# A change to a kernel

A Trainium2 kernel in raw Bass. Each change is traced through the code before it is run; then its result is given, and at the end why.

## The inputs

From the reference program:

~~~python
kernel_name = 'mk_prb_d1_jaxref_r8_b3a478'
_drawn_inputs = setup_inputs
def setup_inputs(seed: int=0):
    np.random.seed(seed)
    _w = jnp.asarray
    def _L0_attn_setup():
        import jax, jax.numpy as jnp
        import numpy as np
        B, N, D_MODEL, H, D_HEAD = (1, 256, 128, 16, 64)
        A0, A1, LIM = (1.0, 1.0, 1.0)
        def _fastmax_causal_p1(q, k, v):
            qn = jnp.max(jnp.linalg.norm(q, axis=-1), axis=-1)[..., None, None]
            kn = jnp.max(jnp.linalg.norm(k, axis=-1), axis=-1)[..., None, None]
            q = LIM * q / qn
            k = LIM * k / kn
            n = q.shape[2]
            kv = jnp.cumsum(k[..., :, None] * v[..., None, :], axis=2)
            num = A0 * jnp.cumsum(v, axis=2) + A1 * jnp.einsum('bhnd,bhnde->bhne', q, kv)
            ksum = jnp.cumsum(k, axis=2)
            den = A0 * jnp.arange(1, n + 1, dtype=q.dtype) + A1 * jnp.einsum('bhnd,bhnd->bhn', q, ksum)
            return num / den[..., None]
        key = jax.random.key(seed)
        ks = jax.random.split(key, 6)
        s = 1.0 / np.sqrt(D_MODEL).astype(np.float32)
        return {'X': jax.random.normal(ks[0], (B, N, D_MODEL), jnp.float32), 'Wq': jax.random.normal(ks[1], (H * D_HEAD, D_MODEL), jnp.float32) * s, 'Wk': jax.random.normal(ks[2], (H * D_HEAD, D_MODEL), jnp.float32) * s, 'Wv': jax.random.normal(ks[3], (H * D_HEAD, D_MODEL), jnp.float32) * s, 'Wo': jax.random.normal(ks[4], (D_MODEL, H * D_HEAD), jnp.float32) * s, 'bo': jnp.zeros((D_MODEL,), jnp.float32)}
    _L0_attn_in = _L0_attn_setup()
    def _L0_ffn_setup():
        import jax, jax.numpy as jnp
        import numpy as np
        NUM_EXPERTS = 8
        TOP_K = 2
        B, T, D, F = (4, 256, 128, 352)
        key = jax.random.key(seed)
        ks = jax.random.split(key, 5)
        return {'x': jax.random.normal(ks[0], (B, T, D), dtype=jnp.float32), 'router_w': jax.random.normal(ks[1], (D, NUM_EXPERTS), dtype=jnp.float32) * 0.02, 'gate_proj': jax.random.normal(ks[2], (NUM_EXPERTS, D, F), dtype=jnp.float32) * 0.02, 'up_proj': jax.random.normal(ks[3], (NUM_EXPERTS, D, F), dtype=jnp.float32) * 0.02, 'down_proj': jax.random.normal(ks[4], (NUM_EXPERTS, F, D), dtype=jnp.float32) * 0.02}
    _L0_ffn_in = _L0_ffn_setup()
    _d = {'L0_attn_X': _L0_attn_in['X'], 'L0_attn_Wq': _L0_attn_in['Wq'], 'L0_attn_Wk': _L0_attn_in['Wk'], 'L0_attn_Wv': _L0_attn_in['Wv'], 'L0_attn_Wo': _L0_attn_in['Wo'], 'L0_attn_bo': _L0_attn_in['bo'], 'L0_ffn_router_w': _L0_ffn_in['router_w'], 'L0_ffn_gate_proj': _L0_ffn_in['gate_proj'], 'L0_ffn_up_proj': _L0_ffn_in['up_proj'], 'L0_ffn_down_proj': _L0_ffn_in['down_proj']}
    _x0 = _d['L0_attn_X']
    _d['L0_attn_X'] = jax.random.normal(jax.random.fold_in(jax.random.key(seed), 1), (8, 1024, 128), dtype=_x0.dtype)
    del _x0
    return _d
def setup_inputs(seed=0):
    import zlib
    import numpy as np
    out = dict(_drawn_inputs(seed))
    spreads = {'L0_attn_bo': (0.0, 0.42)}
    factors = {'L0_ffn_router_w': 8.0,
     'L0_ffn_gate_proj': 8.0,
     'L0_ffn_up_proj': 8.0,
     'L0_ffn_down_proj': 8.0,
     'L0_attn_Wq': 8.0,
     'L0_attn_Wk': 8.0}
    for name, (base, spread) in spreads.items():
        noise = np.random.default_rng([zlib.crc32(name.encode()), seed]).standard_normal(out[name].shape)
        drawn = base * np.exp(spread * noise) if base else spread * noise
        out[name] = jnp.asarray(drawn.astype(out[name].dtype))
    for name, factor in factors.items():
        out[name] = (out[name] * factor).astype(out[name].dtype)
    return out
~~~

## The kernel

This version passes the check below. Parts that the changes do not touch are left out, as marked.

~~~python
import numpy as np
import concourse.bass as bass
from concourse import mybir
from contextlib import ExitStack
B, N, D = 8, 1024, 128
H, DH = 16, 64
E, F = 8, 352
P = 128
C = B * N // P
CB = N // P
HP = H // 2
NCP = CB // 2
SUB = 2 * CB
V1 = DH + 1
K2 = 2
TILES = K2 * C + E
# ... lines 17 to 19 left out
ROW = D + 4
DST, WGT = D, D + 1
# ... lines 22 to 26 left out
XR = 2 * CB
NB = 8
EPS = 1e-5
def build(nc, x, wkq, wv, wo, bo, rw, gate_up_w, down_head, down_tail, out):
# ... lines 31 to 36 left out
    with ctx:
# ... lines 38 to 46 left out
        xa = place("xa", [P, C, D])
        ident = place("ident", [P, P])
        WoT = place("WoT", [P, HP, D])
        bob = place("bob", [P, D])
        causal = place("causal", [P, DH])
        before, ones = place("before", [P, P], bf16, 2), place("ones", [P, P], bf16, 2)
# ... lines 53 to 73 left out
        m1, m2, mm, wtop = place("m1", [P, CB]), place("m2", [P, CB]), place("mm", [P, CB]), place("wtop", [P, K2, CB])
# ... lines 75 to 80 left out
        cq, R = place("cq", [P, 2]), place("R", [P, 4, 2])
        cvec = place("cvec", [P, HP])
        cntf = place("cntf", [P, 2])
        VC = place("VC", [P, HP, V1], bf16, 2)
# ... lines 85 to 94 left out
        qs = place("qs", [P, NCP, HP, 2 * P])
# ... lines 96 to 98 left out
        A = place("A", [P, 2, 2, HP, DH])
# ... lines 100 to 109 left out
        gu = place("gu", [P, E, 2, F])
# ... lines 111 to 123 left out
        guh = place("guh", [P, E, 2, F], f32r)
        at[0] = shared
        ge = place("ge", [P, TILES + 2, E])
        iot = place("iot", [P, TILES + 2])
# ... lines 128 to 131 left out
        gul = place("gul", [P, E, 2, F], f32r)
        at[0] = shared + 4 * 2 * P * HP * NCP
        blank2 = place("blank2", [P, E, ROW])
# ... lines 135 to 149 left out
        bank = [ctx.enter_context(nc.psum_tensor(f"bank{n}", [P, 512], f32)) for n in range(NB)]
        sems = {}
        def sem(name):
            sems[name] = ctx.enter_context(nc.semaphore(name))
            return sems[name]
        phase = sem("phase")
        s_pass = sem("s_pass")
        x_in, w_in = [sem(f"x_in{n}") for n in range(B)], [sem(f"w_in{n}") for n in range(5)]
        s_pool, s_const, s_late = sem("s_pool"), sem("s_const"), sem("s_late")
        s_chain, s_bs, s_stat, s_sqrt, s_rs = sem("s_chain"), sem("s_bs"), sem("s_stat"), sem("s_sqrt"), sem("s_rs")
        s_wh, s_wl, s_wvh, s_wvl = sem("s_wh"), sem("s_wl"), sem("s_wvh"), sem("s_wvl")
        z_tail, z_out = sem("z_tail"), sem("z_out")
        n_xn = sem("n_xn")
        a_x, a_l, a_f, a_n, a_vc, a_c, a_r, a_KT, a_S, a_D, a_I, a_N, a_V, a_T, a_O = (
            sem(f"a_{n}") for n in ("x", "l", "f", "n", "vc", "c", "r", "KT", "S", "D", "I", "N", "V", "T", "O"))
        e_xh, e_xs, e_L, e_f, e_sq, e_mx, e_xsr, e_vcf, e_vc, e_R, e_c, e_rk, e_kn, e_A, e_st, e_rd, e_num, e_v, e_nT, e_y = (
# ... lines 166 to 172 stand in the diff
        f_w, f_wh, f_wl = sem("f_w"), sem("f_wh"), sem("f_wl")
        f_dn, f_dz = sem("f_dn"), sem("f_dz")
        f_xt, f_sc = [sem(f"f_xt{n}") for n in range(RT)], [sem(f"f_sc{n}") for n in range(RT)]
        f_xT, f_xTh, f_xTl, f_wd, f_wi, f_g, f_u, f_sl, f_act, f_aT, f_aTc, f_y, f_yt = (
            sem(f"f_{n}") for n in
            ("xT", "xTh", "xTl", "wd", "wi", "g", "u", "sl", "act", "aT", "aTc", "y", "yt"))
        o_in, o_out = [sem(f"o_in{n}") for n in range(OB)], [sem(f"o_out{n}") for n in range(OB)]
        o_a, o_b = sem("o_a"), sem("o_b")
        f_ms, f_te = sem("f_ms"), sem("f_te")
# ... lines 182 to 191 left out
        def uses_x(G):
            return [("x", G)]
        def uses_logits(G):
            return [("l", G)]
        def uses_fills(G, qk):
            return [("f", G, 4 * qk + g) for g in range(4)]
        def uses_norm(G, qk):
            return [("n", G, qk)]
        def uses_KT(g):
            return [("KT", g, 0), ("KT", g, 1)]
        def uses_S(g):
            return [("S", g, 0), ("S", g, 1)]
        def uses_N(g):
            return [("N", g, hg, par) for hg in range(2) for par in range(2)]
        def uses_D(g):
            return [("D", g, t, hg) for hg in range(2) for t in range(1 if g % CB == CB - 1 else 2)]
        def uses_V(g):
            return [("V", g, 0), ("V", g, 1)]
        def uses_T(g):
            return [("T", g, 0), ("T", g, 1)]
# ... lines 212 to 218 stand in the diff
                    yield from uses_x(j + 2)
                if j > 0:
# ... lines 221 to 271 stand in the diff
            return bank[AT[job] % NB]
        def st_no(b, c, t, hg):
            return (4 * CB - 2) * b + 4 * c + 2 * t + hg + 1
        FREED = {
# ... lines 276 to 279 left out
            "VC": lambda b: (e_vcf, b + 1),
            "C": lambda b: (e_c, b + 1),
            "R": lambda b: (e_rk, b + 1),
            "KT": lambda g, par: (e_kn, 2 * g + par + 1),
            "S": lambda g, par: (e_A, 2 * g + par + 1),
            "D": lambda g, t, hg: (e_st, st_no(g // CB, g % CB, t, hg)),
            "N": lambda g, hg, par: (e_num, 4 * g + 2 * hg + par + 1),
# ... lines 287 to 340 left out
        def _(pool):
# ... lines 342 to 359 left out
            pool.iota(ord8[:], pattern=[[-1, E]], base=E, channel_multiplier=0,
                      allow_small_or_imprecise_dtypes=True).then_inc(s_late, 1)
            pool.iota(run[:], pattern=[[CAP, E]], base=0, channel_multiplier=0,
                      allow_small_or_imprecise_dtypes=True).then_inc(s_late, 1)
            pool.iota(iop[:], pattern=[[0, 1]], base=0, channel_multiplier=1,
                      allow_small_or_imprecise_dtypes=True).then_inc(s_late, 1)
            pool.iota(cntf[:, 0:1], pattern=[[0, 1]], base=0, channel_multiplier=DH,
                      allow_small_or_imprecise_dtypes=True).then_inc(s_late, 1)
            pool.iota(meta[:].rearrange("p (b c) k m -> p b c k m", b=B)[:, :, :, :, 0],
                      pattern=[[N, B], [1, CB], [B * N, K2]], base=0, channel_multiplier=CB,
                      allow_small_or_imprecise_dtypes=True).then_inc(s_late, 1)
            pool.memset(first[:, :, 0:1], 0.0).then_inc(s_late, 1)
            pool.iota(dump[:], pattern=[[P, RT]], base=K2 * B * N, channel_multiplier=1).then_inc(s_late, 1)
            pool.wait_ge(s_late, 9)
            for g in range(4):
                pool.affine_select(out=psel[:], in_=psel[:], compare_op=ALU.not_equal, fill=1.0, base=-32 * g,
                                   pattern=[[-1, 2], [0, DH]], channel_multiplier=1).then_inc(s_late, 1)
                pool.wait_ge(s_late, 10 + g)
            for n in range(6):
                pool.affine_select(out=sel[:], in_=sel[:], compare_op=ALU.not_equal, fill=1.0,
                                   base=-(DH * (n // 3) + SUB * (n % 3)), pattern=[[-1, SUB], [0, DH]],
                                   channel_multiplier=1).then_inc(s_late, 1)
                pool.wait_ge(s_late, 14 + n)
            for n in range(2):
                for r in range(RT):
                    if n > 0:
                        pool.wait_ge(f_sc[r], 16)
                    pool.indirect_dma_start(ys_d, bass.IndirectOffsetOnAxis(ap=dump[:, r:r + 1], axis=0),
# ... lines 388 to 397 stand in the diff
            def scatter(g, k):
                pool.indirect_dma_start(xs_d, bass.IndirectOffsetOnAxis(ap=slot[:, g, k:k + 1], axis=0),
                                        xn[:, g % XR, :], None).then_inc(c_out[k][g % 2], 16)
            def second(g):
                pool.wait_ge(c_out[0][g % 2], 16 * (g // 2 + 1))
                put_meta(g, 1)
                if g >= 2:
# ... lines 405 to 423 stand in the diff
                        second(g - 1)
                second(b * CB + CB - 1)
            last = (B - 1) * CB
            pool.wait_ge(a_N, 2 * (last + 1) + 2)
            pool.memset(blank2[:], 0.0).then_inc(s_blank, 1)
            pool.wait_ge(s_blank, 3)
            pool.iota(blank2[:, :, DST], pattern=[[P, E]], base=K2 * B * N, channel_multiplier=1,
                      allow_small_or_imprecise_dtypes=True).then_inc(s_blank, 1)
            pool.iota(iot[:], pattern=[[1, TILES + 2]], base=0, channel_multiplier=0,
                      allow_small_or_imprecise_dtypes=True).then_inc(s_blank, 1)
            pool.wait_ge(s_blank, 5)
            pool.wait_ge(r_pad, 1)
            for e in range(E):
                pool.indirect_dma_start(xs_d, bass.IndirectOffsetOnAxis(ap=pad[:, e:e + 1], axis=0),
                                        blank2[:, e, :], None).then_inc(z_out, 16)
            pool.wait_ge(a_V, 2 * C)
            pool.memset(dn[:, FT - 1], 0.0).then_inc(f_dz, 1)
            pool.wait_ge(z_out, 16 * E)
            for k in range(K2):
                for s in range(2):
                    pool.wait_ge(c_out[k][s], 16 * (C // 2))
# ... lines 445 to 448 left out
            with pool.Fori(0, TILES // RT) as i4:
# ... lines 450 to 468 left out
        def _(act):
            start_ahead(act, (f_xTh, 1), (f_sl, 1))
            start_ahead(act, (f_yt, 1), spare=2)
            def batch_root(b):
                act.wait_ge(s_stat, b + 1)
                act.activation(tr[:], tv[:], ACT.Sqrt).then_inc(s_sqrt, 1)
            def normalise(g):
                b = g // CB
                act.wait_ge(s_rs, b + 1)
                if b >= 2:
                    act.wait_ge(c_out[1][g % 2], 16 * ((g - XR) // 2 + 1))
                act.activation(xn[:, g % XR, 0:D], xa[:, g, :], ACT.Identity,
                               scale=rstd[:, g:g + 1], bias=nmr[:, g:g + 1]).then_inc(n_xn, 1)
            def x_hi(G):
                act.wait_ge(a_x, G + 1)
                act.activation(xTh[:, G % NCP].rearrange("p c (r i) -> p c r i", r=2),
                               pbank("x", G)[:, 0:2 * P].rearrange("p (c i) -> p c i", c=2).unsqueeze(2).broadcast_to([P, 2, 2, P]),
                               ACT.Copy).then_inc(e_xh, 1)
            def square(G, f):
                group = 2 * G + f // 4
                act.wait_ge(e_f, 8 * G + f + 1)
                if group > 0:
                    act.wait_ge(a_n, group)
                src = ks if f < 4 else qs
                act.activation(sq[:, f % 4], src[:, G % NCP, 2 * (f % 4):2 * (f % 4) + 2, :].rearrange("p h i -> p (h i)"),
                               ACT.Square).then_inc(e_sq, 1)
            def keys_out(g):
                act.wait_ge(a_KT, g + 1)
                for par in range(2):
                    act.activation(kn[:, par].rearrange("p h e -> p (h e)"), pbank("KT", g, par)[:], ACT.Copy).then_inc(e_kn, 1)
            def values_out(g):
                for par in range(2):
                    act.wait_ge(a_V, 2 * g + par + 1)
                    act.activation(vaug[:, g % 2, par, :, 0:DH], pbank("V", g, par)[:].rearrange("p (h e) -> p h e", e=DH),
                                   ACT.Copy).then_inc(e_v, 1)
            def heads_out(g):
                for h in range(2):
# ... lines 506 to 511 stand in the diff
            act.wait_ge(w_in[0], 16)
            for n in range(2):
                act.activation(Wh[:, 512 * n:512 * n + 512], wraw[:, 512 * n:512 * n + 512], ACT.Copy).then_inc(s_wh, 1)
            batch_root(0)
            for g in range(4):
                normalise(g)
            act.wait_ge(w_in[1], 16)
            for n in range(2, 4):
                act.activation(Wh[:, 512 * n:512 * n + 512], wraw[:, 512 * n:512 * n + 512], ACT.Copy).then_inc(s_wh, 1)
            act.wait_ge(w_in[2], 16)
            act.activation(rwh[:], rwf[:], ACT.Copy).then_inc(s_wh, 1)
            x_hi(0)
            x_hi(1)
            for g in range(4, CB):
                normalise(g)
# ... lines 527 to 582 stand in the diff
                act.wait_ge(f_xT, ev(1, i))
                act.wait_ge(f_u, ev(1, i - 2))
                act.activation(xtTh[:, s, :], bank[0][:, 0:P], ACT.Copy).then_inc(f_xTh, 1)
            def result(i, r, s, uses):
                act.wait_ge(f_y, ev(1, i))
                act.wait_ge(f_sc[r], 16 * uses)
                act.activation(yt[:, r, :], bank[6 + s][:, 0:D], ACT.Copy, scale=wd[:, r, 1:2]).then_inc(f_yt, 1)
            tile_hi(0, 0)
            with act.Fori(0, TILES // RT) as i4:
# ... lines 592 to 598 left out
            result(TILES - 2, RT - 2, 0, TILES // RT + 1)
# ... lines 600 to 607 left out
        def _(dve):
# ... lines 609 to 611 left out
            def link(ins):
                links[0] += 1
                ins.then_inc(s_chain, 1)
                dve.wait_ge(s_chain, links[0])
# ... lines 616 to 621 left out
            def chunk_stats(g):
                if g % CB == 0:
                    dve.wait_ge(x_in[g // CB], 16)
                dve.bn_stats(bns[:, g % CB, :], xa[:, g, :]).then_inc(s_bs, 1)
            def batch_stats(b):
                dve.wait_ge(s_bs, CB * (b + 1))
                for c in range(CB):
                    links[0] += 1
                    dve.bn_aggr(mv[:, c, :], bns[:, c, :]).then_inc(s_chain, 1)
                dve.wait_ge(s_chain, links[0])
                dve.tensor_scalar(tv[:], mv[:, :, 1], EPS, None, ALU.add).then_inc(s_stat, 1)
            def batch_scale(b):
                cs = slice(b * CB, (b + 1) * CB)
                dve.wait_ge(s_sqrt, b + 1)
                rsqrt(rstd[:, cs], tv[:], tr[:], tt[:])
                dve.scalar_tensor_tensor(nmr[:, cs], mv[:, :, 0], -1.0, rstd[:, cs], ALU.mult, ALU.mult).then_inc(s_rs, 1)
# ... lines 638 to 650 left out
            def copy_fill(G, f):
                dve.wait_ge(a_f, 8 * G + f + 1)
                dst = ks if f < 4 else qs
                dve.tensor_copy(dst[:, G % NCP, 2 * (f % 4):2 * (f % 4) + 2, :].rearrange("p h i -> p (h i)"),
                                pbank("f", G, f)[:]).then_inc(e_f, 1)
            def logits_out(G):
                j = G % NCP
                dve.wait_ge(a_l, G + 1)
                dve.tensor_copy(L[:, 2 * j:2 * j + 2, :].rearrange("p c e -> p (c e)"), pbank("l", G)[:, 0:2 * E]).then_inc(e_L, 1)
            def norm_max(G, qk):
                dve.wait_ge(a_n, 2 * G + qk + 1)
                dve.tensor_reduce(mx[:, G % NCP, qk, :], pbank("n", G, qk)[:].rearrange("p (l i) -> p l i", l=2),
                                  AX.X, ALU.max).then_inc(e_mx, 1)
            def values_before(b):
                dve.wait_ge(e_xs, NCP * (b + 1))
                link(dve.tensor_tensor_scan(pre[:, 1:SUB + 1], onesf[:], xs[:], 0.0, ALU.mult, ALU.add))
                dve.tensor_copy(xsr[:, 0:3, :], pre[:, 0:SUB].unsqueeze(1).broadcast_to([P, 3, SUB])).then_inc(e_xsr, 1)
# ... lines 668 to 693 left out
                dve.tensor_copy(cvec[:], pbank("C", b)[:, 0:HP]).then_inc(e_c, 1)
# ... lines 695 to 697 left out
            def mask(g):
                dve.wait_ge(a_S, g + 1)
                for par in range(2):
                    dve.scalar_tensor_tensor(A[:, g % 2, par], pbank("S", g, par)[:].rearrange("p (h i) -> p h i", i=DH), 1.0,
                                             causal[:].unsqueeze(1).broadcast_to([P, HP, DH]), ALU.add, ALU.mult).then_inc(e_A, 1)
            def heads(g):
                for hg in range(2):
# ... lines 705 to 708 left out
                    for par in range(2):
                        v = pbank("N", g, hg, par)[:, 0:4 * V1].rearrange("p (h e) -> p h e", e=V1)
                        dve.wait_ge(e_rd, 4 * g + 2 * hg + par + 1)
                        dve.tensor_tensor(num[:, 4 * hg:4 * hg + 4, par, :], v[:, :, 0:DH],
                                          rden[:, hg, par].unsqueeze(2).broadcast_to([P, 4, DH]), ALU.mult).then_inc(e_num, 1)
            def state(g):
                b, c = g // CB, g % CB
                for t in range(1 if c == CB - 1 else 2):
                    for hg in range(2):
                        s, hs = 2 * c + t, slice(4 * hg, 4 * hg + 4)
                        dve.wait_ge(a_D, 2 * g + hg + 1)
                        d = pbank("D", g, t, hg)[:, 0:4 * V1]
# ... lines 721 to 726 left out
                        else:
                            if t == 1:
                                dve.wait_ge(e_st, st_no(b, c, 0, hg))
# ... lines 730 to 737 stand in the diff
                link(dve.tensor_tensor(eqw[:], eqw[:], ord8[:].unsqueeze(1).broadcast_to(bc), ALU.mult))
                link(dve.tensor_reduce(slf[:, 0], eqw[:], AX.X, ALU.max))
                link(dve.tensor_tensor(oh[:, k], ord8[:].unsqueeze(1).broadcast_to(bc),
                                       slf[:, 0].unsqueeze(2).broadcast_to(bc), ALU.is_equal))
            def choose(b):
                if b == 0:
                    dve.wait_ge(s_late, 8)
                dve.wait_ge(e_L, NCP * (b + 1))
                link(dve.tensor_reduce(m1[:], L[:], AX.X, ALU.max))
                first_of(m1, L, 0)
                link(dve.scalar_tensor_tensor(L2[:].rearrange("p c e -> p (c e)"),
                                              oh[:, 0].rearrange("p c e -> p (c e)"), -3.0e38,
                                              L[:].rearrange("p c e -> p (c e)"), ALU.mult, ALU.add))
                link(dve.tensor_reduce(m2[:], L2[:], AX.X, ALU.max))
                dve.tensor_tensor(mm[:], m2[:], m1[:], ALU.subtract).then_inc(s_mm, 1)
                first_of(m2, L2, 1)
                link(dve.tensor_tensor(ohs[:], oh[:, 0].rearrange("p c e -> p e c"), oh[:, 1].rearrange("p c e -> p e c"), ALU.add))
# ... lines 755 to 759 left out
            def place_rows(b):
# ... lines 761 to 815 left out
            batch_scale(0)
# ... lines 817 to 824 left out
            dve.tensor_scalar(cntf[DH:P, 0:1], cntf[DH:P, 0:1], -float(DH * DH), None, ALU.add).then_inc(s_chain, 1)
            links[0] += 1
            dve.tensor_scalar(cntf[:, 1:2], negf[:, 0:1], 1.0, None, ALU.add).then_inc(s_chain, 1)
            dve.wait_ge(s_chain, links[0])
            link(dve.tensor_tensor(cntf[:, 0:1], cntf[:, 0:1], cntf[:, 1:2], ALU.mult))
            link(dve.tensor_copy(VC[:, :, DH], cntf[:, 0:1].broadcast_to([P, HP])))
            dve.wait_ge(s_wh, 5)
# ... lines 832 to 838 stand in the diff
                    for n in range(2):
                        o = slice(512 * n, 512 * n + 512)
                        dve.wait_ge(s_wvh, n + 1)
                        dve.tensor_tensor(Wvl[:, o], wvraw[:, o], Wvh[:, o], ALU.subtract).then_inc(s_wvl, 1)
                logits_out(j)
                if j < 2:
# ... lines 845 to 915 stand in the diff
                dve.tensor_tensor(xtTl[:, s, :], bank[0][:, 0:P], xtTh[:, s, :], ALU.subtract).then_inc(f_xTl, 1)
            def tile_meta(i, r):
                dve.wait_ge(f_wi, ev(1, i - RT))
                dve.wait_ge(f_yt, ev(1, i - RT))
                dve.tensor_copy(wd[:, r, :], xt[:, r, D:D + 2]).then_inc(f_wd, 1)
# ... lines 921 to 927 left out
            with dve.Fori(0, TILES // RT) as i4:
# ... lines 929 to 946 left out
        def _(pe):
# ... lines 948 to 954 left out
            def transpose_x(G):
                wait_bank(pe, "x", G)
                pe.wait_ge(n_xn, 2 * G + 2)
                for i in range(2):
                    last = pe.transpose(pbank("x", G)[:, P * i:P * i + P], xn[:, (2 * G + i) % XR, 0:D], ident[:])
                last.then_inc(a_x, 1)
# ... lines 961 to 980 left out
            def norms(G, qk):
                wait_bank(pe, "n", G, qk)
                pe.wait_ge(e_sq, 8 * G + 4 * qk + 4)
                for g in range(4):
                    last = pe.matmul(pbank("n", G, qk)[32 * g:32 * g + 32, :], nsel[:], sq[:, g], start=True, stop=True,
                                     tile_position=(0, 32 * g))
                last.then_inc(a_n, 1)
# ... lines 988 to 1005 left out
            def spread(b):
                wait_bank(pe, "C", b)
                pe.wait_ge(e_R, b + 1)
                if b == 0:
                    pe.wait_ge(s_late, 19)
                pe.matmul(pbank("C", b)[:, 0:HP], psel[:], R[:].rearrange("p g l -> p (g l)"), start=True, stop=True).then_inc(a_c, 1)
            def rank(b):
                wait_bank(pe, "R", b)
                pe.wait_ge(s_rows, b + 1)
                pe.matmul(pbank("R", b)[:, 0:E], before[:], rowsum[:], start=True, stop=True)
                pe.matmul(pbank("R", b)[:, E:2 * E], ones[:], rowsum[:], start=True, stop=True).then_inc(a_r, 1)
# ... lines 1017 to 1078 left out
            def outer(g):
# ... lines 1080 to 1082 left out
                for hg in range(2):
                    for t in ts:
                        wait_bank(pe, "D", g, t, hg)
                    for i in range(4):
                        for t in ts:
                            for par in range(2):
                                r = halves(t ^ par)
                                last = pe.matmul(pbank("D", g, t, hg)[halves(par), V1 * i:V1 * i + V1], kn[r, par, 4 * hg + i, :],
                                                 vaug[r, g % 2, par, 4 * hg + i, :], start=True, stop=True)
                    last.then_inc(a_D, 1)
            def turn(g):
                for h in range(2):
                    wait_bank(pe, "T", g, h)
                    pe.wait_ge(e_num, 4 * g + 2 * h + 2)
                    for i in range(4):
                        last = pe.transpose(pbank("T", g, h)[:, P * i:P * i + P],
                                            num[:, 4 * h + i].rearrange("p a e -> p (a e)"), ident[:])
                    last.then_inc(a_T, 1)
            def project(g):
                wait_bank(pe, "O", g)
                if g == 0:
                    pe.wait_ge(w_in[4], 32)
                pe.wait_ge(e_nT, 2 * g + 2)
                for p in range(HP):
                    last = pe.matmul(pbank("O", g)[:, 0:D], numT[:, p, :], WoT[:, p, :], start=(p == 0), stop=(p == HP - 1))
                last.then_inc(a_O, 1)
# ... lines 1109 to 1115 stand in the diff
                if j < 2:
                    transpose_x(j + 2)
                if j > 0:
                    norms(j - 1, 1)
# ... lines 1120 to 1173 stand in the diff
                pe.reg_load(expert_reg[r % 4], tile_e[0:1, bass.ds(i + 2, 1)])
            def tile_expert(r):
                return pe.snap(expert_reg[r % 4], min_val=0, max_val=E - 1)
            def transpose_tile(i, r):
                pe.wait_ge(f_xTl, ev(1, i - 1))
                pe.transpose(bank[0][:, 0:P], xt[:, r, 0:D], ident[:]).then_inc(f_xT, 1)
            def gate_up(i, s, ex, g, free, done):
                pe.wait_ge(free, ev(1, i - 2))
                wh = guh[:, bass.ds(ex, 1), g, :].rearrange("p a f -> p (a f)")
                wl = gul[:, bass.ds(ex, 1), g, :].rearrange("p a f -> p (a f)")
                split3(bank[1 + 2 * g + s][:, 0:F], xtTh[:, s, :], xtTl[:, s, :], wh, wl).then_inc(done, 1)
            def transpose_hidden(i, s):
                pe.wait_ge(f_act, ev(1, i))
                pe.wait_ge(f_aTc, ev(1, i - 1))
                for t in range(FT):
                    last = pe.transpose(bank[5][:, P * t:P * t + P], act_[:, s, P * t:P * t + P], ident[:])
                last.then_inc(f_aT, 1)
            def down_(i, s, ex):
                pe.wait_ge(f_aTc, ev(1, i))
                pe.wait_ge(f_yt, ev(1, i - 2))
                for t in range(FT):
                    last = pe.matmul(bank[6 + s][:, 0:D], aT[:, s, t, :], dn[:, t, bass.ds(ex, 1), :].rearrange("p a f -> p (a f)"),
# ... lines 1196 to 1252 left out
~~~

## The check

Each version is built for the chip and then run in the instruction-level simulator with its race detector on. The run must end, and the outputs must be finite and agree with the reference within bounds. A version can fail by a data race, a semaphore race, a deadlock, NaN or inf, wrong values, a read of memory that it has not written, or a refusal by the build. The simulator fills memory that was never written with NaN and refuses most reads of bytes that still belong to an earlier tile. The race detector takes semaphore waits and drains, with what follows from them, as order. Queue order serves between TensorE's matmuls and transposes, except in the row-tile case below; on another engine it does not order a compute instruction's write after an earlier compute instruction's read, whatever the distance. It also counts as data races, when nothing orders them, two engines on one PSUM bank and 32-partition quadrant, reads included; two matmuls from different row tiles of one tiling mode into one bank and quadrant; and two Pool instructions in which different Q7 cores both read or both write the same 16 partitions, the cores being counted from each operand's start partition. A wait on an engine's compute instruction covers its earlier compute instructions. Most reads of SBUF or PSUM bytes last written under another tensor's name are refused, padding included.

## Change 1, to the kernel above

~~~diff
--- before.py
+++ after.py
@@ -166,7 +166,7 @@
             sem(f"e_{n}") for n in ("xh", "xs", "L", "f", "sq", "mx", "xsr", "vcf", "vc", "R", "c", "rk", "kn", "A", "st",
                                     "rd", "num", "v", "nT", "y"))
         s_mx, s_croot, s_mm, s_exp, s_rows = sem("s_mx"), sem("s_croot"), sem("s_mm"), sem("s_exp"), sem("s_rows")
-        e_q0, e_q, e_xb, r_slot, r_pad = sem("e_q0"), sem("e_q"), sem("e_xb"), sem("r_slot"), sem("r_pad")
+        e_q0, e_q, r_slot, r_pad = sem("e_q0"), sem("e_q"), sem("r_slot"), sem("r_pad")
         c_m = [sem("c_m0"), sem("c_m1")]
         c_out = [[sem(f"c_out{k}{s}") for s in range(2)] for k in range(K2)]
         s_blank = sem("s_blank")
@@ -212,7 +212,7 @@
         def psum_order():
             for j in range(2):
                 yield from uses_x(j)
-            for j in range(3):
+            for j in range(NCP):
                 yield from uses_fills(j, 0)
                 yield from uses_logits(j)
                 if j < 2:
@@ -221,51 +221,55 @@
                     yield from uses_norm(j - 1, 1)
                 yield from uses_fills(j, 1)
                 yield from uses_norm(j, 0)
-            for b in range(-1, B):
-                G0 = NCP * (b + 1)
-                if b >= 0:
-                    for c in range(CB):
-                        g = b * CB + c
-                        if c < CB - 1:
-                            yield from uses_KT(g + 1)
-                            yield from uses_S(g + 1)
-                        yield from uses_N(g)
-                        if c < CB - 1:
-                            yield from uses_D(g + 1)
-                        if b < B - 1 and c >= 3:
-                            yield from uses_norm(G0 + (c - 3) // 2, (c - 3) % 2)
-                        if c == 1:
-                            yield ("R", b)
-                        if c + 2 < CB:
-                            yield from uses_V(g + 2)
-                        if c > 0:
-                            yield ("O", g - 1)
-                        if b < B - 1 and c >= 2:
-                            yield from uses_fills(G0 + (c - 2) // 2, c % 2)
-                            if c % 2 == 0:
-                                yield from uses_logits(G0 + (c - 2) // 2)
-                        if b < B - 1 and c % 2 == 1:
-                            yield from uses_x(G0 + c // 2)
-                        yield from uses_T(g)
-                if b < B - 1:
-                    g = (b + 1) * CB
-                    yield from uses_fills(G0 + 3, 0)
-                    yield from uses_norm(G0 + 2, 1)
-                    yield from uses_logits(G0 + 3)
-                    yield from uses_fills(G0 + 3, 1)
-                    yield from uses_norm(G0 + 3, 0)
-                    if b >= 0:
-                        yield ("O", g - 1)
-                    yield from uses_V(g)
-                    yield from uses_norm(G0 + 3, 1)
+            yield ("VC", 0)
+            yield from uses_V(0)
+            yield from uses_norm(3, 1)
+            yield from uses_V(1)
+            yield from uses_KT(0)
+            yield ("C", 0)
+            yield from uses_S(0)
+            yield from uses_D(0)
+            yield from uses_KT(1)
+            for g in range(C):
+                b, c = g // CB, g % CB
+                G, more = NCP * (b + 1) + c // 2, b < B - 1
+                yield from uses_N(g)
+                if g + 1 < C:
+                    yield from uses_D(g + 1)
+                if c == CB - 1 and more:
                     yield ("VC", b + 1)
-                    yield from uses_V(g + 1)
-                    yield from uses_KT(g)
+                    yield from uses_norm(G, 0)
+                    yield from uses_fills(G, 1)
+                    yield from uses_V(g + 2)
+                    yield from uses_norm(G, 1)
+                    yield ("O", g - 1)
+                    yield from uses_T(g)
                     yield ("C", b + 1)
-                    yield from uses_S(g)
-                    yield from uses_D(g)
-                else:
-                    yield ("O", C - 1)
+                    yield from uses_S(g + 1)
+                    yield from uses_KT(g + 2)
+                    continue
+                if c % 2 == 0 and more:
+                    yield from uses_x(G)
+                if g + 2 < C:
+                    yield from uses_V(g + 2)
+                if g > 0:
+                    yield ("O", g - 1)
+                if c == 1:
+                    yield ("R", b)
+                if g + 2 < C:
+                    yield from uses_KT(g + 2)
+                if c == 0:
+                    yield from uses_S(g + 1)
+                if c < CB - 2:
+                    yield from uses_S(g + 2)
+                if more:
+                    if c > 0:
+                        yield from uses_norm(G - 1 + c % 2, 1 - c % 2)
+                    yield from uses_fills(G, c % 2)
+                    if c % 2 == 0:
+                        yield from uses_logits(G)
+                yield from uses_T(g)
+            yield ("O", C - 1)
         JOBS = list(psum_order())
         AT = {job: n for n, job in enumerate(JOBS)}
         def pbank(*job):
@@ -388,10 +392,6 @@
                                             blank[:, 0, 0:D], None).then_inc(f_sc[r], 16)
             for r in range(RT):
                 pool.wait_ge(f_sc[r], 32)
-            def scale_q(b, c):
-                pool.wait_ge(e_c, b + 1)
-                q_ = qs[:, c // 2, :, P * (c % 2):P * (c % 2) + P]
-                pool.tensor_tensor(q_, q_, cvec[:].unsqueeze(2).broadcast_to([P, HP, P]), ALU.mult).then_inc(e_q, 1)
             def put_meta(g, k):
                 pool.tensor_copy(xn[:, g % XR, D:D + 2], meta[:, g, k, :]).then_inc(c_m[k], 1)
                 pool.wait_ge(c_m[k], g + 1)
@@ -405,19 +405,12 @@
                     pool.wait_ge(c_out[1][g % 2], 16 * (g // 2))
                 scatter(g, 1)
             for b in range(B):
-                scale_q(b, 1)
-                scale_q(b, 2)
-                pool.wait_ge(w_in[4], 32)
-                pool.wait_ge(n_xn, CB * (b + 1))
-                xb = xa[:, b * CB:(b + 1) * CB, :]
-                pool.tensor_tensor(xb, xb, bob[:].unsqueeze(1).broadcast_to([P, CB, D]), ALU.add).then_inc(e_xb, 1)
-                for c in range(3, CB):
-                    scale_q(b, c)
                 pool.wait_ge(r_slot, b + 1)
                 if b == 0:
                     pool.wait_ge(z_tail, 16)
                 for c in range(CB):
                     g = b * CB + c
+                    pool.wait_ge(a_N, 2 * (b * CB + 2 + (c if b < B - 1 else c // 2)) + 1)
                     put_meta(g, 0)
                     scatter(g, 0)
                     if c > 0:
@@ -506,6 +499,12 @@
                     act.wait_ge(a_T, 2 * g + h + 1)
                     act.activation(numT[:, 4 * h:4 * h + 4, :].rearrange("p h i -> p (h i)"), pbank("T", g, h)[:],
                                    ACT.Copy).then_inc(e_nT, 1)
+            def scale_q(b, c):
+                act.wait_ge(e_c, b + 1)
+                for p in range(HP):
+                    q_ = qs[:, c // 2, p, P * (c % 2):P * (c % 2) + P]
+                    last = act.activation(q_, q_, ACT.Copy, scale=cvec[:, p:p + 1])
+                last.then_inc(e_q, 1)
             def scale_root(b):
                 act.wait_ge(s_mx, b + 1)
                 act.activation(ra[:], mxa[:], ACT.Sqrt).then_inc(s_croot, 1)
@@ -527,56 +526,69 @@
             act.wait_ge(w_in[3], 16)
             for n in range(2):
                 act.activation(Wvh[:, 512 * n:512 * n + 512], wvraw[:, 512 * n:512 * n + 512], ACT.Copy).then_inc(s_wvh, 1)
-            for j in range(3):
+            for j in range(NCP):
                 for f in range(4):
                     square(j, f)
                 if j < 2:
                     x_hi(j + 2)
+                if j == 2:
+                    batch_root(1)
+                    normalise(CB)
+                    normalise(CB + 1)
                 for f in range(4, 8):
                     square(j, f)
-            batch_root(1)
-            for b in range(-1, B):
-                G0 = NCP * (b + 1)
-                if b >= 0:
-                    for c in range(CB):
-                        g = b * CB + c
-                        if c > 0:
-                            heads_out(g - 1)
-                        if c < CB - 1:
-                            keys_out(g + 1)
-                        if c == 1:
-                            act.wait_ge(s_mm, b + 1)
-                            act.activation(mm[:], mm[:], ACT.Exp).then_inc(s_exp, 1)
-                        if c + 2 < CB:
-                            values_out(g + 2)
-                        if b < B - 1 and c >= 2:
-                            for f in range(4):
-                                square(G0 + (c - 2) // 2, 4 * (c % 2) + f)
-                        if b < B - 1 and c % 2 == 0:
-                            normalise(CB * (b + 1) + c)
-                            normalise(CB * (b + 1) + c + 1)
-                        if b < B - 1 and c % 2 == 1:
-                            x_hi(G0 + c // 2)
-                        if b < B - 2 and c == 7:
-                            batch_root(b + 2)
-                        if b == B - 1 and c >= 6:
-                            if c == 6:
-                                act.wait_ge(f_w, 16)
-                                act.wait_ge(a_N, 2 * (g - 1) + 2)
-                                act.wait_ge(z_out, 16 * E)
-                                act.wait_ge(f_te, 1)
-                            for e in range(4 * (c - 6), 4 * (c - 6) + 4):
-                                act.activation(guh[:, e], gu[:, e], ACT.Copy).then_inc(f_wh, 1)
-                g = (b + 1) * CB
-                if b >= 0:
+            values_out(0)
+            scale_root(0)
+            values_out(1)
+            keys_out(0)
+            scale_q(0, 1)
+            keys_out(1)
+            scale_q(0, 2)
+            for g in range(C):
+                b, c = g // CB, g % CB
+                G, more = NCP * (b + 1) + c // 2, b < B - 1
+                if g > 0:
                     heads_out(g - 1)
-                if b < B - 1:
-                    for f in range(8):
-                        square(G0 + 3, f)
-                    values_out(g)
+                if c == CB - 1 and more:
+                    if b < B - 2:
+                        normalise(CB * (b + 2))
+                        normalise(CB * (b + 2) + 1)
+                    for f in range(4, 8):
+                        square(G, f)
+                    values_out(g + 2)
                     scale_root(b + 1)
-                    values_out(g + 1)
-                    keys_out(g)
+                    scale_q(b + 1, 1)
+                    keys_out(g + 2)
+                    scale_q(b + 1, 2)
+                    continue
+                if c % 2 == 0 and more:
+                    x_hi(G)
+                if g + 2 < C:
+                    values_out(g + 2)
+                if c == 1:
+                    act.wait_ge(s_mm, b + 1)
+                    act.activation(mm[:], mm[:], ACT.Exp).then_inc(s_exp, 1)
+                if g + 2 < C:
+                    keys_out(g + 2)
+                if c + 3 < CB:
+                    scale_q(b, c + 3)
+                if c == 5 and b < B - 2:
+                    batch_root(b + 2)
+                if c % 2 == 1 and more:
+                    normalise(CB * (b + 1) + c + 1)
+                    normalise(CB * (b + 1) + c + 2)
+                if more:
+                    for f in range(4):
+                        square(G, 4 * (c % 2) + f)
+                if b == B - 1 and c >= 6:
+                    if c == 6:
+                        act.wait_ge(f_w, 16)
+                        act.wait_ge(a_N, 2 * (g - 1) + 2)
+                        act.wait_ge(z_out, 16 * E)
+                        act.wait_ge(f_te, 1)
+                    for e in range(4 * (c - 6), 4 * (c - 6) + 4):
+                        act.activation(guh[:, e], gu[:, e], ACT.Copy).then_inc(f_wh, 1)
+            heads_out(C - 1)
             act.preload_act_table(ACT.Silu)
             barrier(act, 1)
             def tile_hi(i, s):
@@ -730,8 +742,13 @@
                             dve.tensor_tensor(new, d, st[:, s % 4, hs, :].rearrange("p h e -> p (h e)"), ALU.add).then_inc(e_st, 1)
             def attended(g):
                 dve.wait_ge(a_O, g + 1)
-                dve.wait_ge(e_xb, g // CB + 1)
                 dve.tensor_tensor(xa[:, g, :], pbank("O", g)[:, 0:D], xa[:, g, :], ALU.add).then_inc(e_y, 1)
+            def add_bias(b):
+                if b == 0:
+                    dve.wait_ge(w_in[4], 32)
+                dve.wait_ge(n_xn, CB * (b + 1))
+                xb = xa[:, b * CB:(b + 1) * CB, :]
+                link(dve.tensor_tensor(xb, xb, bob[:].unsqueeze(1).broadcast_to([P, CB, D]), ALU.add))
             bc = [P, CB, E]
             def first_of(best, src, k):
                 link(dve.tensor_tensor(eqw[:], src[:], best[:].unsqueeze(2).broadcast_to(bc), ALU.is_equal))
@@ -832,7 +849,7 @@
             dve.tensor_tensor(rwl[:], rwf[:], rwh[:], ALU.subtract).then_inc(s_wl, 1)
             x_lo(0)
             x_lo(1)
-            for j in range(3):
+            for j in range(NCP):
                 for f in range(4):
                     copy_fill(j, f)
                 if j == 0:
@@ -845,71 +862,76 @@
                     x_lo(j + 2)
                 if j > 0:
                     norm_max(j - 1, 1)
+                if j == 1:
+                    for c in range(CB, 2 * CB):
+                        chunk_stats(c)
+                    batch_stats(1)
                 for f in range(4, 8):
                     copy_fill(j, f)
                 norm_max(j, 0)
-            for c in range(CB, 2 * CB):
-                chunk_stats(c)
-            batch_stats(1)
-            batch_scale(1)
-            for b in range(-1, B):
-                G0 = NCP * (b + 1)
-                if b >= 0:
-                    for c in range(CB):
-                        g = b * CB + c
-                        if c < CB - 1:
-                            mask(g + 1)
-                        heads(g)
-                        if c < CB - 1:
-                            state(g + 1)
-                        if b < B - 1 and c >= 3:
-                            norm_max(G0 + (c - 3) // 2, (c - 3) % 2)
-                        if c > 0:
-                            attended(g - 1)
-                        if c == 0:
-                            choose(b)
-                        if c == 1:
-                            place_rows(b)
-                        if b < B - 1 and c >= 2:
-                            for f in range(4):
-                                copy_fill(G0 + (c - 2) // 2, 4 * (c % 2) + f)
-                            if c % 2 == 0:
-                                logits_out(G0 + (c - 2) // 2)
-                        if b < B - 1 and c % 2 == 1:
-                            x_lo(G0 + c // 2)
-                        if b < B - 2:
-                            chunk_stats((b + 2) * CB + c)
-                            if c == 7:
-                                batch_stats(b + 2)
-                        if b == B - 1 and c == 2:
-                            dve.wait_ge(s_blank, 5)
-                            tiles_of()
-                        if b == B - 1 and c >= 6:
-                            for e in range(4 * (c - 6), 4 * (c - 6) + 4):
-                                dve.wait_ge(f_wh, e + 1)
-                                dve.tensor_tensor(gul[:, e], gu[:, e], guh[:, e], ALU.subtract).then_inc(f_wl, 1)
-                g = (b + 1) * CB
-                if b < B - 1:
+                if j == 2:
+                    batch_scale(1)
+            values_before(0)
+            values_parts(0)
+            norm_max(3, 1)
+            scale_of(0)
+            scale_out(0)
+            mask(0)
+            state(0)
+            for g in range(C):
+                b, c = g // CB, g % CB
+                G, more = NCP * (b + 1) + c // 2, b < B - 1
+                heads(g)
+                if g + 1 < C:
+                    state(g + 1)
+                if c == CB - 1 and more:
+                    values_parts(b + 1)
+                    norm_max(G, 0)
+                    for f in range(4, 8):
+                        copy_fill(G, f)
+                    norm_max(G, 1)
+                    scale_of(b + 1)
+                    attended(g - 1)
+                    scale_out(b + 1)
+                    mask(g + 1)
+                    continue
+                if c % 2 == 0 and more:
+                    x_lo(G)
+                if c == 6 and more:
+                    values_before(b + 1)
+                if g > 0:
+                    attended(g - 1)
+                if c == 0:
+                    choose(b)
+                    add_bias(b)
+                if c == 1:
+                    place_rows(b)
+                if c == 0:
+                    mask(g + 1)
+                if c < CB - 2:
+                    mask(g + 2)
+                if b < B - 2 and c < 4:
+                    chunk_stats((b + 2) * CB + 2 * c)
+                    chunk_stats((b + 2) * CB + 2 * c + 1)
+                if b < B - 2 and c == 4:
+                    batch_stats(b + 2)
+                if b < B - 2 and c == 6:
+                    batch_scale(b + 2)
+                if more:
+                    if c > 0:
+                        norm_max(G - 1 + c % 2, 1 - c % 2)
                     for f in range(4):
-                        copy_fill(G0 + 3, f)
-                    norm_max(G0 + 2, 1)
-                    logits_out(G0 + 3)
-                    for f in range(4, 8):
-                        copy_fill(G0 + 3, f)
-                    values_before(b + 1)
-                    norm_max(G0 + 3, 0)
-                    if b >= 0:
-                        attended(g - 1)
-                    norm_max(G0 + 3, 1)
-                    scale_of(b + 1)
-                    scale_out(b + 1)
-                    values_parts(b + 1)
-                    if 0 <= b < B - 2:
-                        batch_scale(b + 2)
-                    mask(g)
-                    state(g)
-                else:
-                    attended(C - 1)
+                        copy_fill(G, 4 * (c % 2) + f)
+                    if c % 2 == 0:
+                        logits_out(G)
+                if b == B - 1 and c == 2:
+                    dve.wait_ge(s_blank, 5)
+                    tiles_of()
+                if b == B - 1 and c >= 6:
+                    for e in range(4 * (c - 6), 4 * (c - 6) + 4):
+                        dve.wait_ge(f_wh, e + 1)
+                        dve.tensor_tensor(gul[:, e], gu[:, e], guh[:, e], ALU.subtract).then_inc(f_wl, 1)
+            attended(C - 1)
             barrier(dve, 1)
             def tile_lo(i, s):
                 dve.wait_ge(f_xTh, ev(1, i))
@@ -1109,7 +1131,7 @@
             pe.wait_ge(s_const, 15)
             transpose_x(0)
             transpose_x(1)
-            for j in range(3):
+            for j in range(NCP):
                 for f in range(4):
                     fill(j, f)
                 logits(j)
@@ -1120,54 +1142,57 @@
                 for f in range(4, 8):
                     fill(j, f)
                 norms(j, 0)
-            for b in range(-1, B):
-                G0 = NCP * (b + 1)
-                if b >= 0:
-                    for c in range(CB):
-                        g = b * CB + c
-                        if c < CB - 1:
-                            keys(g + 1)
-                            scores(g + 1)
-                        heads_from(g)
-                        if c < CB - 1:
-                            outer(g + 1)
-                        if b < B - 1 and c >= 3:
-                            norms(G0 + (c - 3) // 2, (c - 3) % 2)
-                        if c == 1:
-                            rank(b)
-                        if c + 2 < CB:
-                            values(g + 2)
-                        if c > 0:
-                            project(g - 1)
-                        if b < B - 1 and c >= 2:
-                            for f in range(4):
-                                fill(G0 + (c - 2) // 2, 4 * (c % 2) + f)
-                            if c % 2 == 0:
-                                logits(G0 + (c - 2) // 2)
-                        if b < B - 1 and c % 2 == 1:
-                            transpose_x(G0 + c // 2)
-                        turn(g)
-                if b < B - 1:
-                    g = (b + 1) * CB
+            sums(0)
+            values(0)
+            norms(3, 1)
+            values(1)
+            keys(0)
+            spread(0)
+            scores(0)
+            outer(0)
+            keys(1)
+            for g in range(C):
+                b, c = g // CB, g % CB
+                G, more = NCP * (b + 1) + c // 2, b < B - 1
+                heads_from(g)
+                if g + 1 < C:
+                    outer(g + 1)
+                if c == CB - 1 and more:
+                    sums(b + 1)
+                    norms(G, 0)
+                    for f in range(4, 8):
+                        fill(G, f)
+                    values(g + 2)
+                    norms(G, 1)
+                    project(g - 1)
+                    turn(g)
+                    spread(b + 1)
+                    scores(g + 1)
+                    keys(g + 2)
+                    continue
+                if c % 2 == 0 and more:
+                    transpose_x(G)
+                if g + 2 < C:
+                    values(g + 2)
+                if g > 0:
+                    project(g - 1)
+                if c == 1:
+                    rank(b)
+                if g + 2 < C:
+                    keys(g + 2)
+                if c == 0:
+                    scores(g + 1)
+                if c < CB - 2:
+                    scores(g + 2)
+                if more:
+                    if c > 0:
+                        norms(G - 1 + c % 2, 1 - c % 2)
                     for f in range(4):
-                        fill(G0 + 3, f)
-                    norms(G0 + 2, 1)
-                    logits(G0 + 3)
-                    for f in range(4, 8):
-                        fill(G0 + 3, f)
-                    norms(G0 + 3, 0)
-                    if b >= 0:
-                        project(g - 1)
-                    values(g)
-                    norms(G0 + 3, 1)
-                    sums(b + 1)
-                    values(g + 1)
-                    keys(g)
-                    spread(b + 1)
-                    scores(g)
-                    outer(g)
-                else:
-                    project(C - 1)
+                        fill(G, 4 * (c % 2) + f)
+                    if c % 2 == 0:
+                        logits(G)
+                turn(g)
+            project(C - 1)
             barrier(pe, 1)
             expert_reg = [pe.alloc_register(f"expert{n}") for n in range(4)]
             def load_expert(i, r):
~~~

### Trace

**Step 1. The hunks, in order.**
- Semaphore `e_xb` goes.
- `psum_order` is rewritten: four prologue passes, then one loop over `g in range(C)`. This changes the job-to-bank map for x, f, l, n, VC, V, KT, C, S, D, N, O, R, T.
- Pool loses `scale_q` and the bias add on `xa`. It gains, per chunk, `pool.wait_ge(a_N, 2 * (b * CB + 2 + (c if b < B - 1 else c // 2)) + 1)`.
- ACT gains `scale_q`: eight in-place activations on `qs` with `scale=cvec[:, p:p+1]`, then one `e_q` increment. Its main loop is reordered.
- DVE: `attended` drops its `e_xb` wait, `add_bias` is new, and the main loop is reordered.
- PE: the main loop is reordered to match `psum_order`.

**Step 2. Does `psum_order` still match PE issue order?** Prologue tail: `VC0, V0, n(3,1), V1, KT0, C0, S0, D0, KT1` against `sums(0), values(0), norms(3,1), values(1), keys(0), spread(0), scores(0), outer(0), keys(1)`. They are equal. An ordinary trip is N, D, x, V, O, R, KT, S, S, n, f, l, T on both sides. At c = 7 both give N, D, VC, n, f, V, n, O, T, C, S, KT. The map agrees.

**Step 3. Is ACT's `scale_q` legal and ordered?** It reads and writes `qs` in SBUF with a [P,1] scale, which ScalarE accepts. ACT's own `square` reads `qs` earlier, and queue order does not cover that write after a read. The chain is `e_sq`, `norms`, `a_n`, `norm_max`, then DVE's later `cvec` copy with `e_c`, and `act.wait_ge(e_c, b + 1)` closes it. The count stays seven per batch: chunks 1 and 2 before the batch loop, then `c + 3` for c = 0..4, which gives 3..7. How `scores` waits on `e_q` is left out.

**Step 4. Does `add_bias` race with `normalise` on `xa`?** It waits `n_xn >= CB*(b+1)`, so every read of batch b by ACT is complete. `link` orders the write before `attended` of the same batch. `bob` is covered at b = 0 by `w_in[4] >= 32`. With this, the dropped `e_xb` wait has a replacement.

**Step 5. Are the in-place slot reuses safe?**
- `ks` slot `c//2` is refilled at even c. Scores through chunk c+2 and `keys(g + 2)` are issued earlier on PE, and `copy_fill` waits `a_f`.
- `qs` is refilled at odd c, after `heads_from(g)`.
- `kn` is rewritten by `keys_out(g + 2)`, whose `a_KT` wait follows `outer(g + 1)` on PE.
- `vaug[:, g % 2]` is rewritten after `a_V` of g+2, which follows `heads_from(g)`.
- `L` slot 0 is rewritten at c = 0 after `choose(b)`, whose reads are linked.

**Step 6. Statistics for batch b+2.** `batch_stats` is at DVE c = 4, `batch_root` at ACT c = 5, `batch_scale` at DVE c = 6, and `normalise(CB*(b+2))` at ACT c = 7. Each wait looks back to an earlier trip. In the prologue, `normalise(CB)` at j = 2 waits for `batch_scale(1)`, which follows `norm_max(2, 0)`. That needs `square(2, 0..3)`, issued before `normalise`. No cycle appears.

**Step 7. Does Pool's new `a_N` wait fit, first and middle batches?** `outer`'s a_D and the kernel's uses (`2 * (g - 1) + 2` for a whole chunk, `2 * (last + 1) + 2`) show two `a_N` increments per chunk, so `2*k + 1` means the first half of `heads_from(k)`. Batch 0 waits 5, 7, ..., 19, that is chunks 2 to 9. ACT's `normalise(16)` at g = 7 needs the second scatter of chunk 0, done on Pool's c = 1 trip, at `a_N >= 7`. PE reaches that at g = 3. Batch b's last waits reach into batch b+1 at c = 1, while `normalise` of chunk 8(b+2)+7 comes at c = 5 there. This part runs.

**Step 8. The last batch.** With b = 7, b*CB = 56, the waits are:
- c = 0, 1: 2*58 + 1 = 117.
- c = 2, 3: 119.
- c = 4, 5: 121.
- c = 6, 7: 2*61 + 1 = 123.

So Pool leaves the batch loop only after the first half of `heads_from(61)`, in PE's trip c = 5. What stands behind that loop on Pool? `pool.wait_ge(a_N, 2 * (last + 1) + 2)` (116), then `pool.memset(blank2[:], 0.0).then_inc(s_blank, 1)`, `pool.wait_ge(s_blank, 3)` and the two iotas that bring `s_blank` to 5.

**Step 9. Who waits for `s_blank` = 5?** DVE: `if b == B - 1 and c == 2: dve.wait_ge(s_blank, 5)`, at the end of trip g = 58. Can the five come from elsewhere? Pool itself waits for 3 after its memset and for 5 after the two iotas, so the count reaches 5 only with those two post-loop iotas, unless an unseen line adds more. None is printed.

**Step 10. How far can PE run while DVE stands at g = 58?** DVE has finished `heads(58)`, `state(59)` and `mask(60)`. PE can finish trip 58 and may issue `heads_from(59)`, which takes `a_N` to 2*60 = 120 at most. Trip 59 ends in `turn(59)`, which has `pe.wait_ge(e_num, 4 * g + 2 * h + 2)`, that is 238. `e_num` for chunk 59 comes only from DVE's `heads(59)`, behind the blocked wait. `heads_from(60)` is queued after `turn(59)`, so `a_N` never reaches 121.

**Step 11. Closing the loop.** Pool passes 117 and 119, then stops at c = 4 on `a_N >= 121`. DVE waits for Pool's `s_blank`, PE for DVE's `e_num`, and Pool for PE's `a_N`. Was it there before? The removed Pool code had no `a_N` wait inside the loop. The 116 after it is `heads_from(57)`, which PE reaches at c = 1, before DVE's c = 2 wait. The new line makes the cycle.

**Step 12. Weighing.** The cycle does not depend on timing: each wait is in program order on its engine, and the values miss by at least one on every schedule. No race or unwritten read was found earlier in the printed lines. The forecast is a hang in the last batch, with Pool, DVE and PE waiting on each other.

Verdict before the run: it deadlocks (chance of passing: 4 in 100).

### Result

The version deadlocked.

~~~text
DeadlockException: Deadlock detected!
simulate(): machine quiescent with 30 timeline(s) still parked — deadlock:
  core 0 I-1365: parked on SemWait { wait: SyncWait { sync_type: semaphore, id: 141, ant_name: Some("a_N"), wait_mode: sem_ge_imm, wait_value: Some(121), wait_reg: None }, receive_overhead_ns: 35 }
  core 0 I-181: parked on SemWait { wait: SyncWait { sync_type: semaphore, id: 185, ant_name: Some("f_dz"), wait_mode: sem_ge_imm, wait_value: Some(1), wait_reg: None }, receive_overhead_ns: 0 }
  core 0 I-23926: parked on SemWait { wait: SyncWait { sync_type: semaphore, id: 161, ant_name: Some("e_num"), wait_mode: sem_ge_imm, wait_value: Some(237), wait_reg: None }, receive_overhead_ns: 29 }
  core 0 I-3822: parked on SemWait { wait: SyncWait { sync_type: semaphore, id: 142, ant_name: Some("a_V"), wait_mode: sem_ge_imm, wait_value: Some(123), wait_reg: None }, receive_overhead_ns: 8 }
[cut]
~~~

## Trying a fix

Steps 8 to 11 found this cycle: Pool is parked on `a_N` 121. The `e_num` 237 is `FREED["N"](59, 0, 0)`, so `values(61)` stops before `turn(59)`; ACT's `a_V` 123 follows. With the `blank2` memset and the two iotas left behind Pool's batch loop and `tiles_of()` at c = 2, Pool's last-batch pacing must stay at or below 120; `c // 4` gives 117 and 119.

~~~diff
--- before.py
+++ after.py
@@ -411,5 +411,5 @@
                 for c in range(CB):
                     g = b * CB + c
-                    pool.wait_ge(a_N, 2 * (b * CB + 2 + (c if b < B - 1 else c // 2)) + 1)
+                    pool.wait_ge(a_N, 2 * (b * CB + 2 + (c if b < B - 1 else c // 4)) + 1)
                     put_meta(g, 0)
                     scatter(g, 0)
~~~

The last batch now waits for 117 four times and 119 four times. The cut run shows 119 being passed while DVE stands at chunk 58, so Pool reaches its `blank2` fill and raises `s_blank` to 5. Program order on every engine stays as it was, and the later `a_N` wait for 116 still guards the overlay. The remaining risk is a race or deadlock in the tail, or in left-out lines, that the hang hid. Chance of passing: 82 in 100.

The patched version passed the check.

The run confirms that a last-batch ceiling of 119 ends the hang; it was in the simulator, not on a chip. The patch cures the cycle but gives up part of the added pacing in the last batch. Moving `tiles_of()` to c = 5 would likely keep it, untested. The bound of 120 holds while `tiles_of()` stands at c = 2 and the `blank2` memset and the two iotas stand behind Pool's batch loop. The bodies of `wait_bank` and `values` are left out, but the printed lines and the messages bear out the stop in `values(61)`: its first job stands eight places after `("N", 59, 0, 0)` in `psum_order`, hence on the same bank, and `turn` waits only for even counts of `e_num`.

## Why change 1 failed

The deciding rule comes from the code: each engine's program holds its later instructions behind an unmet wait, so an increment placed after a loop comes too late for an engine that needs it, directly or through a third, before it can reach a count that the loop waits for. Before the change Pool's batch loop waited for no `a_N`, and the 116 behind it was within PE's reach. A chip would hang as well (not run); the Trainium skill's page on debugging hangs lists unsatisfiable semaphore waits as a cause.

The trace in hindsight. The forecast was right, and steps 8 to 11 decided it.

Step 5 overstates one case: at c = 6 `if c < CB - 2` leaves out `scores(g + 2)`, so scores are issued only through chunk c + 1, which is all that `ks` slot 3 needs. Step 10 names `turn(59)` at 238 as PE's block; that wait is indeed unreachable, but PE parked earlier, on `e_num` 237, the bank wait of `values(61)`. The cycle is the same.

Step 3 puts `scale_q` of chunks 1 and 2 before the loop, which holds for batch 0 only; for later batches it is issued in the c = 7 trip of the batch before, and the count of seven stands. Step 3 left open how `scores` waits on `e_q`, and steps 2 and 7 read left-out bodies (`sums`, `heads_from`) from their names and counts. Step 9's reservation about unseen `s_blank` increments is settled by the hang. The patched version's pass fits the closings of steps 3 to 6, in the simulator only.

To carry over. When a change adds a progress wait to one engine's loop, list the increments that stand after that loop on the same engine, and check whether the awaited engine depends, directly or through a third, on one of them before it reaches the awaited count.
